# A change to a kernel

A Trainium2 kernel in raw Bass. Each change is traced through the code before it is run; then its result is given, and at the end why.

## The kernel

This version passes the check below. Parts that the changes do not touch are left out, as marked.

~~~python
from contextlib import ExitStack
import numpy as np
import concourse.bass as bass
from concourse import mybir
F32 = mybir.dt.float32
I32 = mybir.dt.int32
U32 = mybir.dt.uint32
BF16 = mybir.dt.bfloat16
F32R = mybir.dt.float32r
ALU = mybir.AluOpType
ACT = mybir.ActivationFunctionType
AX = mybir.AxisListType.X
P = 128
NB = 16
NT = 32
PHASES = (0, 7)
NEG = -1e30
TW = 11036
# ... lines 19 to 23 left out
L0F = [("gk", 16), ("gb", 16), ("w1", 1024), ("w3", 1024), ("w2", 2048), ("sw1", 128),
       ("sw3", 128), ("sw2", 128)]
L1F = [("phi", 2048), ("phib", 2048), ("phic", 16), ("ew", 8192)]
# ... lines 27 to 33 left out
L2F = [("wg", 16), ("w1", 2048), ("b1", 16), ("w3", 2048), ("b3", 16), ("w2", 2048), ("b2", 128)]
L3F = [("wg", 8), ("w1", 2048), ("w3", 2048), ("w2", 2048)]
PACKS = {"const": CONST, "mods": MODS, "l0a": L0A, "l0f": L0F, "l1f": L1F, "eb": EB, "sm": SM,
         "l2f": L2F, "l3f": L3F}
def width(spec):
    return sum(w for _, w in spec)
class Chain:
    def __init__(self, sem):
        self.sem, self.n = sem, 0
    def then(self, inst):
        inst.then_inc(self.sem, 1)
        self.n += 1
        return self.n
    def hold(self, e):
        if self.n:
            e.wait_ge(self.sem, self.n)
class Sig:
    def __init__(self, sem, base):
        self.sem, self.base = sem, base
    def __call__(self, v):
        return self.sem, self.base + v
def past(e, sig, v):
    if v > 0:
        e.wait_ge(sig.sem, sig.base + v)
def done(inst, sig, when=True):
    if when:
        inst.then_inc(sig.sem, 1)
class Region:
    def __init__(self, ap, width_):
        self.ap, self.w, self.at = ap, width_, 0
    def get(self, n):
        a = self.at
        self.at += n
        assert self.at <= self.w, (self.at, self.w)
        return self.ap[:, a:a + n]
    def many(self, n, w):
        return [self.get(w) for _ in range(n)]
def views(tile, spec, at=0):
    out = {}
    for n, w in spec:
        out[n] = tile[:, at:at + w]
        at += w
    return out
class K:
    pass
def sems(k, kind, **totals):
    out = {}
    for n, total in totals.items():
        key = f"{kind}_{n}"
        if key not in k.counted:
            k.counted[key] = [k.ctx.enter_context(k.nc.semaphore(key)), 0]
        sem, base = k.counted[key]
        out[n] = Sig(sem, base)
        k.counted[key][1] = base + total
    return out
def setup(nc, ctx, dram, out):
    k = K()
    k.nc, k.ctx, k.dram, k.out = nc, ctx, dram, out
    k.counted = {}
    sem = lambda n: ctx.enter_context(nc.semaphore(n))
    one = lambda n: Sig(sem(n), 0)
    k.cd, k.cp, k.ca, k.cq = (Chain(sem(f"s_{n}")) for n in ("dve", "pe", "act", "pool"))
    k.dsem = {n: sem(f"d_{n}") for n in list(PACKS) + ["x", "out"]}
# ... lines 97 to 102 stand in the diff
    k.W1 = sb("W1", width(L1F))
    k.W2 = sb("W2", width(L2F))
    k.W3 = sb("W3", width(SM))
    k.C_tile = sb("C", width(CONST))
    k.C = views(k.C_tile, CONST)
    k.modT = sb("modT", 4 * 96)
    k.gbbc = sb("gbbc", 2048)
# ... lines 110 to 114 left out
    k.s_aggr, k.s_h, k.s_turned, k.s_xn = one("s_aggr"), one("s_h"), one("s_turned"), one("s_xn")
    k.s_var, k.s_std = one("s_var"), one("s_std")
    k.s_row, k.s_rows = (one(f"s_gate_{n}") for n in ("row", "rows"))
    k.s_mexp, k.s_msT, k.s_mmm, k.s_mod = (one(f"s_mod_{n}") for n in ("exp", "sT", "mm", "mod"))
    k.n_stats = 0
    k.bank = [ctx.enter_context(nc.psum_tensor(f"ps{i}", [P, 512], F32)) for i in range(8)]
    return k
def load(k, e, name, tile):
    w = width(PACKS[name])
    e.dma_start(tile[:, 0:w], k.dram[name][:, :]).then_inc(k.dsem[name], 16)
def transpose(k, e, out, in_):
    return e.transpose(out, in_, k.C["ident"])
def stats(k, e, i):
    n = k.n_stats
    k.n_stats += 1
    st = k.st6[:, 6 * (n % 4):6 * (n % 4) + 6]
    past(e, k.s_aggr, n - 3)
    k.cd.then(e.bn_stats(st, k.X[:, i * 128:(i + 1) * 128]))
    k.cd.hold(e)
    e.bn_aggr(k.MV[:, 2 * i:2 * i + 2], st).then_inc(k.s_aggr.sem, 1)
# ... lines 135 to 138 left out
    r.at = width(MODS)
# ... lines 140 to 142 left out
    e.wait_ge(k.dsem["const"], 16)
    e.wait_ge(k.dsem["mods"], 16)
# ... lines 145 to 147 left out
    e.wait_ge(k.dsem["const"], 16)
# ... lines 149 to 155 left out
    e.wait_ge(k.dsem["const"], 16)
# ... lines 157 to 175 left out
    c.then(e.scalar_tensor_tensor(out=b, in0=g, scalar=-1.0, in1=g, op0=ALU.mult, op1=ALU.max))
# ... lines 177 to 182 left out
    g.l, g.no = l, no
# ... lines 184 to 192 left out
def gate_rows_act(k, g, e):
    for h in range(4):
        e.wait_ge(*k.s_row(4 * g.no + h + 1))
        e.activation(k.gbbc[:, 512 * h:512 * h + 512], k.bank[7 - h % 2][:, :], ACT.Copy).then_inc(k.s_rows.sem, 1)
def layernorm_plan(k, l, sub, no, region):
    n = K()
    n.no, n.s_c = no, 96 * l + 48 * sub
# ... lines 200 to 202 left out
    n0 = region.at
    n.xn = region.many(8, 128)
    region.at = n0
# ... lines 206 to 219 left out
def layernorm_pe(k, n, e, logits=None):
# ... lines 221 to 232 left out
    e.activation(n.v1, n.v1, ACT.Sqrt, bias=0.0, scale=1.0).then_inc(k.s_std.sem, 1)
# ... lines 234 to 241 left out
    a.l, a.w, a.t_w, a.no = l, w, t_w, no
    a.nG, a.HG, a.d, a.CH = 8, 8, 64, 4
    a.scale = a.d ** -0.5
# ... lines 245 to 259 left out
    a.Sb, a.Tb, a.Ob, a.side, a.acc = b_[0:3], b_[3:5], b_[5], b_[6], b_[7]
# ... lines 261 to 273 left out
        at = lambda lag: i - lag if 0 <= i - lag < a.units else None
# ... lines 275 to 341 left out
        g0 = 64 * (i // 2 % 2)
# ... lines 343 to 352 left out
    for i, at, odd, ahead, n in attention_rounds(a):
# ... lines 354 to 377 left out
    s, w, c_ = a.s, a.w, k.cd
# ... lines 379 to 385 left out
        rows = slice(64 * r, 64 * r + 64)
# ... lines 387 to 405 left out
                            a.side[:, 256:512].rearrange("p (t w) -> p t w", t=2), bv, ALU.add).then_inc(s["free"].sem, 1)
# ... lines 407 to 458 left out
    for i, at, odd, ahead, n in attention_rounds(a):
# ... lines 460 to 527 left out
    for i, at, odd, ahead, n in attention_rounds(a):
# ... lines 529 to 554 left out
        for at, c in ((0, 4), (512, 0)):
# ... lines 556 to 561 left out
    a.l, a.no, a.causal, a.w, a.t_w = l, no, causal, w, t_w
    a.scale = 8 ** -0.5
    a.slots = 4 * NB
    a.w1 = 128 if causal else 256
# ... lines 566 to 572 left out
    a.wo, a.msel, a.rows = R.get(128), R.get(4), [R.many(2, 32) for _ in range(2)]
# ... lines 574 to 736 left out
def heads_dve(k, a, e):
    s, w, c_ = a.s, a.w, k.cd
# ... lines 739 to 757 left out
    for step, n in heads_steps(a):
# ... lines 759 to 809 left out
        elif step in ("nat0", "nat1"):
# ... lines 811 to 814 left out
            o, free = heads_filled(a, e, step, n)
# ... lines 816 to 820 left out
        elif step == "wo":
            o, free = heads_filled(a, e, step, n)
            e.tensor_copy(a.wo, o[:, 0:128]).then_inc(free.sem, 1)
        elif step == "x":
            x = k.X[:, n * 256:n * 256 + 256]
            o, free = heads_filled(a, e, step, n)
# ... lines 827 to 831 left out
def heads_act(k, a, e):
# ... lines 833 to 836 left out
    for step, n in heads_steps(a):
        if step == "far":
            if n >= 2:
                e.wait_ge(*filled("pv", n - 2))
            for g in range(4):
                e.wait_ge(*s["far"](4 * n + g + 1))
                e.activation(a.PT[n % 2][:, 512 * g:512 * g + 256 + a.w1], a.far[g][:, 0:256 + a.w1], ACT.Exp, bias=0.0,
                             scale=a.scale).then_inc(s["exp"].sem, 1)
        elif step == "lat":
            if n >= 2:
                e.wait_ge(*filled("v", n - 2))
            o, free = heads_filled(a, e, step, n)
            e.activation(a.lats[n % 2][0:96, :], o[0:96, 0:256], ACT.Copy, bias=0.0, scale=1.0).then_inc(free.sem, 1)
        elif step in PARTS:
# ... lines 851 to 855 left out
            if a.causal:
                past(e, s["low"], m - 1)
                o, free = heads_filled(a, e, step, n)
# ... lines 859 to 864 left out
        elif step == "mt":
            past(e, s["far"], 16 * (n - 1))
            o, free = heads_filled(a, e, step, n)
            e.activation(a.mT[n % 2], o[:, 0:256], ACT.Copy, bias=0.0, scale=1.0).then_inc(free.sem, 1)
        elif step == "out":
# ... lines 870 to 873 left out
            o, free = heads_filled(a, e, step, n)
            e.activation(a.yT[n % 2], o[:, 0:256], ACT.Identity, bias=a.bga[:, n:n + 1],
                         scale=k.modT[:, 96 * a.l + 32 + n:96 * a.l + 33 + n]).then_inc(free.sem, 1)
        elif step == "back":
            if n >= 2:
                e.wait_ge(*filled("out", n - 2))
            o, free = heads_filled(a, e, step, n)
            e.activation(a.oc[n % 2], o[:, 0:256], ACT.Copy, bias=0.0, scale=1.0).then_inc(free.sem, 1)
def heads_pool(k, a, e):
    s = a.s
    e.wait_ge(*k.s_h(16 * a.no + 16))
    e.wait_ge(*a.t_w)
# ... lines 886 to 903 left out
                            channel_multiplier=-1).then_inc(s["kept"].sem, 1)
def v3(ap, n):
# ... lines 906 to 912 stand in the diff
            c.then(q.tensor_tensor(C4[:, :, e, 0:e], vals[:, :, 0:e], vals[:, :, e:e + 1].broadcast_to([P, NT, e]),
# ... lines 914 to 919 stand in the diff
    n = 8 if f.l == 3 else 16
    wg = f.w["gk"] if f.l == 0 else f.w["wg"]
    def batch(b):
        if b == 0:
            e.wait_ge(*f.ends[1])
        e.wait_ge(*k.s_h(16 * f.no + b + 1))
        for i in (2 * b, 2 * b + 1):
            done(e.matmul(k.bank[4][:, n * i:n * i + n], k.HT[:, 128 * i:128 * i + 128], wg, start=True, stop=True),
# ... lines 928 to 942 stand in the diff
    q.wait_ge(*f.s["gexp"](1))
    c.then(q.tensor_scalar(s, s, 1.0, None, ALU.add))
# ... lines 945 to 969 left out
    if l == 2:
        c.then(q.tensor_scalar(gr, gr, -1.0, None, ALU.add))
# ... lines 972 to 978 stand in the diff
    c.then(q.tensor_tensor(wt, m, rk, ALU.mult))
    c.hold(q)
# ... lines 981 to 984 left out
        c.hold(q)
    c.then(q.reciprocal(den, den))
# ... lines 987 to 1013 stand in the diff
    s, w, l, E = f.s, f.w, f.l, f.E
    for sem, v in f.ends:
# ... lines 1016 to 1035 stand in the diff
            e.matmul(k.bank[2 * (u % 2) + 1][:, :], w3, x, start=True, stop=True).then_inc(s["lifted"].sem, 1)
        if u >= 1:
# ... lines 1038 to 1064 stand in the diff
    gate_rows_act(k, f.gate, e)
    for sem, v in f.ends:
        e.wait_ge(sem, v)
    e.wait_ge(*s["comb"](1))
    for u in range(8 * E):
        x_e = u % E
# ... lines 1071 to 1087 stand in the diff
            x_e = u % E
            u_ = k.bank[2 * (u % 2) + 1]
# ... lines 1090 to 1142 stand in the diff
                    stats(k, e, 4 * B + 2 * hb)
                    stats(k, e, 4 * B + 2 * hb + 1)
def moe_pool(k, f, e):
# ... lines 1146 to 1152 stand in the diff
            o = f.ym[B % 2][:, 256 * hb:256 * hb + 256]
            e.wait_ge(*s["sum"](v + 1))
            past(e, s["tox"], B - 1)
            e.tensor_tensor(o.rearrange("p (t d) -> p t d", t=2),
                            f.acc[B % 2][:, 256 * hb:256 * hb + 256].rearrange("p (t d) -> p t d", t=2), g,
                            ALU.mult).then_inc(s["scaled"].sem, 1)
            x = k.X[:, 256 * b:256 * b + 256]
            e.wait_ge(*s["scaled"](3 * B + (3 if hb else 1)))
            e.tensor_tensor(x, x, o, ALU.add).then_inc(s["tox" if hb else "scaled"].sem, 1)
def pick_plan(k, l, no, gate, t_w, r):
    f = K()
    f.l, f.no, f.gate, f.t_w = l, no, gate, t_w
    f.w = views(k.W1, L3F)
    f.hrow, f.flat = k.hrow, k.out.rearrange("b t d -> (b t) d")
    f.S, f.Y, f.A, f.E0 = r.many(4, 256)
    f.sg, f.kk, f.t, f.cd, f.pr, f.thr, f.mx, f.need, f.c8, f.top = r.many(10, 8)
    f.two, f.run, f.dst, f.pre = r.many(4, 512)
# ... lines 1170 to 1176 left out
    f.sums, f.idx, f.wt = r.get(160), r.get(32), r.get(32)
    f.sil = r.many(3, 512)
    free = Region(k.W1[:, width(L3F):width(L1F)], width(L1F) - width(L3F))
    f.is_lo = [free.get(512).bitcast(BF16) for _ in range(8)]
    f.xT = free.many(2, 512)
    low = Region(k.W2, width(L2F))
    f.hx = low.get(4096)
    f.ys = low.many(2, 512)
    third = Region(k.W3, width(SM))
    f.h, f.xg = third.many(4, 512), third.many(3, 1024)
# ... lines 1187 to 1194 stand in the diff
def pick_rows(k, f, e):
# ... lines 1196 to 1205 stand in the diff
        i = 4 * g + j
        done(transpose(k, e, k.bank[g % 4][:, 128 * j:128 * j + 128], k.HT[:, 128 * i:128 * i + 128]), f.s["turned"], j == 3)
def pick_pe(k, f, e):
    s, w, banks = f.s, f.w, (k.bank[5], k.bank[6])
    for sem, v in f.ends:
        e.wait_ge(sem, v)
    e.wait_ge(*k.s_rows(4 * f.gate.no + 4))
    e.matmul(k.bank[7][:, 0:128], k.C["ones"], k.C["tri"], start=True, stop=True)
    e.matmul(k.bank[7][:, 128:256], k.C["tri"], k.C["ones"], start=True, stop=True).then_inc(s["numbers"].sem, 1)
# ... lines 1215 to 1219 left out
    e.matmul(banks[1][:, 0:8], k.C["ones"][0:8, :], f.top[0:8, :], start=True, stop=True).then_inc(s["answered"].sem, 1)
    pick_back(k, f, e, 2)
    pick_back(k, f, e, 3)
    for n in range(COUNTS):
        e.wait_ge(*s["asked"](n + 3))
        e.matmul(banks[n % 2][:, 0:8], k.C["ones"], f.c8, start=True, stop=True).then_inc(s["answered"].sem, 1)
# ... lines 1226 to 1229 left out
    e.matmul(banks[1][:, :], k.C["ones"], f.two, start=True, stop=True).then_inc(s["answered"].sem, 1)
# ... lines 1231 to 1233 left out
    for i in range(NT):
        one = f.is_lo[i % 8].rearrange("p (n e) -> p n e", e=8)
        e.wait_ge(*s["one"](i + 1))
        for x in range(8):
            done(e.matmul(k.bank[7][:, 20 * x:20 * x + 20], one[:, :, x], planes[:, :, i, :, x],
                          start=(i == 0 and x == 0), stop=(i == NT - 1 and x == 7)), s["found"], x == 7)
        if i == 8:
            e.wait_ge(*s["asked"](COUNTS + 4))
# ... lines 1242 to 1248 stand in the diff
                 s["turned"], j == 3)
        e.wait_ge(*s["taken"](x + 9))
        for u in (2 * x, 2 * x + 1):
            past(e, s["silu"], u - 1)
            e.matmul(k.bank[2 * (u % 2)][:, :], w["w1"][:, 128 * u:128 * u + 128], f.xT[x % 2], start=True,
                     stop=True).then_inc(s["gated"].sem, 1)
            past(e, s["hidden"], u - 1)
            e.matmul(k.bank[2 * (u % 2) + 1][:, :], w["w3"][:, 128 * u:128 * u + 128], f.xT[x % 2], start=True,
                     stop=True).then_inc(s["lifted"].sem, 1)
        e.wait_ge(*s["hidden"](2 * x + 2))
# ... lines 1259 to 1265 left out
def pick_act(k, f, e):
    s = f.s
    gate_rows_act(k, f.gate, e)
    for sem, v in f.ends:
        e.wait_ge(sem, v)
    def back(g):
        e.wait_ge(*s["turned"](g + 1))
        e.activation(f.hx[:, 512 * g:512 * g + 512], k.bank[g % 4][:, :], ACT.Copy, bias=0.0,
                     scale=1.0).then_inc(s["taken"].sem, 1)
# ... lines 1275 to 1279 left out
    e.activation(f.own, k.bank[7][:, 128:129], ACT.Copy, bias=0.0, scale=1.0).then_inc(s["numbered"].sem, 1)
# ... lines 1281 to 1283 left out
    e.activation(f.E0, f.E0, ACT.Exp, bias=0.0, scale=1.0).then_inc(s["gexp"].sem, 1)
    for g in range(2, 8):
        back(g)
    for x in range(8):
# ... lines 1288 to 1290 left out
        for u in (2 * x, 2 * x + 1):
            e.wait_ge(*s["gated"](u + 1))
            past(e, s["hidden"], u - 2)
            e.activation(f.sil[u % 3], k.bank[2 * (u % 2)][:, :], ACT.Silu, bias=0.0,
                         scale=1.0).then_inc(s["silu"].sem, 1)
def pick_dve(k, f, q):
    c_, s, banks = k.cd, f.s, (k.bank[5], k.bank[6])
    S, Y, A, E0 = f.S, f.Y, f.A, f.E0
    sg, kk, t, cd, pr, thr, mx, need, c8 = f.sg, f.kk, f.t, f.cd, f.pr, f.thr, f.mx, f.need, f.c8
    e_t = lambda ap: ap.rearrange("p (t e) -> p e t", e=8)
    over = lambda ap: ap.unsqueeze(1).broadcast_to([P, NT, 8])
    for sem, v in f.ends:
# ... lines 1303 to 1346 left out
    half = lambda ap: ap.rearrange("p (x c) -> p x c", x=2)
# ... lines 1348 to 1350 left out
    z, src, dst = 1, f.run, f.dst
    while z < NT:
# ... lines 1353 to 1356 left out
        src, dst = dst, src
# ... lines 1358 to 1363 left out
    B = f.slot
# ... lines 1365 to 1373 left out
    c_.then(q.scalar_tensor_tensor(out=Y, in0=Y, scalar=1.0, in1=B, op0=ALU.add, op1=ALU.mult))
# ... lines 1375 to 1385 left out
    at = lambda ap: ap.rearrange("p (t h e) -> p t h e", h=4, e=8)
# ... lines 1387 to 1422 left out
    for x in range(8):
        for u in (2 * x, 2 * x + 1):
            q.wait_ge(*s["silu"](u + 1))
            q.wait_ge(*s["lifted"](u + 1))
            past(q, s["down"], x - 1)
            q.tensor_tensor(f.h[u % 4], k.bank[2 * (u % 2) + 1][:, :], f.sil[u % 3], ALU.mult).then_inc(s["hidden"].sem, 1)
        q.wait_ge(*s["down"](x + 1))
        if x >= 2:
            q.wait_ge(f.d_add, 64 * (x - 1))
# ... lines 1432 to 1437 left out
def pick_pool(k, f, e):
    s, cp = f.s, k.cq
    r, back = f.rest, f.back
    e.wait_ge(*s["gexp"](1))
    src = f.E0
    for v in range(3):
        cp.then(e.tensor_copy(f.parts[v], src))
        cp.hold(e)
        if v < 2:
            cp.then(e.tensor_copy(back, f.parts[v]))
            cp.hold(e)
            cp.then(e.tensor_tensor(r, src, back, ALU.subtract))
            cp.hold(e)
            src = r
    e.nop().then_inc(s["split"].sem, 1)
    idx = f.idx.bitcast(U32)
    def fetch(n):
# ... lines 1455 to 1463 stand in the diff
    for x in range(8):
        e.wait_ge(*s["ys"](x + 1))
        if x:
            e.wait_ge(f.d_add, 64 * x)
        for j in range(4):
            e.indirect_dma_start(f.flat[:, :], bass.IndirectOffsetOnAxis(ap=idx[:, 4 * x + j:4 * x + j + 1], axis=0),
                                 f.ys[x % 2][:, 128 * j:128 * j + 128], None, compute_op=ALU.add).then_inc(f.d_add, 16)
# ... lines 1471 to 1474 left out
def soft_plan(k, no, *t_w):
    f = K()
    f.no, f.w, f.t_w = no, views(k.W1, L1F), t_w
# ... lines 1478 to 1484 left out
    f.E = r.many(2, 2048) + [f.yt, k.W2[:, 4096:6144]]
    f.bias, f.eighths = k.QK[0:16, 0:2048], k.QK[0:16, 2048:2176]
    r.at = n1
# ... lines 1488 to 1491 left out
    r.at = n1
    f.ET = [r.get(8192), f.w["ew"]]
    rw.at = 0
    f.dl, f.mT = rw.many(2, 512), rw.get(512)
    f.mb, f.yo, f.all = rw.many(2, 512), rw.many(2, 512), rw.many(2, 512)
    f.s1 = sems(k, "soft", turned=8, htok_a=4, htok_d=4, bias_a=1, bias_d=1, logits=4 * NT, taken=4 * NT, max=NT, slot=NT,
                shift=NT, exps=NT, inv=NT, soft=NT, gather=NT)
    f.s2 = sems(k, "soft", xt=1, turned=4, stats=1, std=1, norm=1, tanh=1, back=4, copied=4, y=4, yt=4)
    f.s3 = sems(k, "soft", turned=8, mT=8, sel=8, mb=8, logits=128, shift=128, exps=128, added=8, total=8, inv=16, soft=128,
                comb=128, gate=8, x=8)
# ... lines 1502 to 1505 left out
    for sem, v in f.t_w:
        e.wait_ge(sem, v)
def soft_pe(k, f, e):
    s, w, bank = f.s1, f.w, k.bank
# ... lines 1510 to 1527 left out
                         stop=True).then_inc(s["logits"].sem, 1)
# ... lines 1529 to 1551 left out
    turn = bank[7]
# ... lines 1553 to 1565 left out
        B, t = divmod(n, 16)
# ... lines 1567 to 1569 left out
                     stop=True).then_inc(s["logits"].sem, 1)
# ... lines 1571 to 1582 left out
                     start=(c == 0), stop=(c == 15)).then_inc(s["comb"].sem, 1)
# ... lines 1584 to 1594 left out
    s, w, bank, c_ = f.s1, f.w, k.bank, k.cd
    turn = bank[7]
# ... lines 1597 to 1636 left out
    e.tensor_scalar(f.sd, mv2[:, :, 1], 1e-5, None, ALU.add).then_inc(s["stats"].sem, 1)
# ... lines 1638 to 1654 left out
        B, t = divmod(n, 16)
# ... lines 1656 to 1679 left out
    s, w, bank = f.s1, f.w, k.bank
# ... lines 1681 to 1714 left out
        B, t = divmod(n, 16)
# ... lines 1716 to 1749 left out
        B, t = divmod(n, 16)
        E = f.ET[B % 2]
# ... lines 1752 to 1766 left out
    f.no, f.w, f.t_w = no, w, t_w
    r, r1, rw = Region(k.T, TW), Region(k.W1, width(L1F)), Region(k.W2, width(L2F))
    f.s = sems(k, "r1", **dict.fromkeys(("zero", "proj", "ra", "rd", "decay", "lev", "prod", "merge", "off",
        "ym", "yo", "st", "dx", "xm", "one", "rk", "var", "std"), 0))
# ... lines 1771 to 1785 left out
    for sem, v in f.t_w:
# ... lines 1787 to 1804 left out
    for B in range(9):
# ... lines 1806 to 1823 left out
        for j, (rows, c0, c1, a, b) in enumerate(parts):
# ... lines 1825 to 1920 left out
    for B in range(8):
# ... lines 1922 to 1934 left out
    bank = lambda i: k.bank[4 + (13 * B + i) % 3]
# ... lines 1936 to 1954 left out
    e.activation(d, d, ACT.Exp, scale=-1.0).then_inc(s["decay"].sem, 1)
# ... lines 1956 to 1993 left out
    for B in range(8):
# ... lines 1995 to 2005 left out
    w, s, c_ = f.w, f.s, k.cd
    x, dx = k.HT[:, 512 * B:512 * B + 512], f.dxa[B % 2]
    bank = lambda i: k.bank[4 + (13 * B + i) % 3]
# ... lines 2009 to 2030 left out
    s, c_ = f.s, k.cd
# ... lines 2032 to 2089 left out
    s, w, c_ = f.s2, f.w, k.cd
# ... lines 2091 to 2102 left out
    for B in range(10):
# ... lines 2104 to 2148 left out
def program(nc, dram, out, phases):
    ctx = ExitStack()
    with ctx:
        k = setup(nc, ctx, dram, out)
        d = {n: (s, 16) for n, s in k.dsem.items()}
        sm = views(k.W3, SM)
        mod = modulation_plan(k)
        r = lambda: Region(k.T, TW)
        ln = [None] * 8
        ln[0] = layernorm_plan(k, 0, 0, 0, r())
        a0 = attention_plan(k, 0, 0, views(k.W1, L0A), d["l0a"])
# ... lines 2160 to 2166 stand in the diff
        f1 = soft_plan(k, 3, d["l1f"], d["l0f"])
        ln[4] = layernorm_plan(k, 2, 0, 4, r())
        f2 = rwkv_plan(k, 4, sm, d["sm"], d["l1f"], d["l0f"])
        r1 = r()
        g2 = gate_rows_plan(k, 2, 1)
        ln[5] = layernorm_plan(k, 2, 1, 5, r1)
# ... lines 2173 to 2175 left out
        r1 = r()
        g3 = gate_rows_plan(k, 3, 2)
        ln[7] = layernorm_plan(k, 3, 1, 7, r1)
        f4 = pick_plan(k, 3, 7, g3, d["l3f"], r1)
# ... lines 2180 to 2182 left out
        def _(e):
            load(k, e, "const", k.C_tile)
            load(k, e, "mods", k.T)
            e.dma_start(k.X[:, :], dram["x"][:, :]).then_inc(k.dsem["x"], 16)
            load(k, e, "l0a", k.W1)
            load(k, e, "l0f", k.W2)
            e.wait_ge(*done_by(1))
# ... lines 2190 to 2195 stand in the diff
            e.wait_ge(*d["l0f"])
            load(k, e, "l2f", k.W2)
            e.wait_ge(*d["l1f"])
            load(k, e, "l3f", k.W1)
            e.wait_ge(*done_by(7))
            e.dma_start(out.rearrange("b (t p) d -> p (b t) d", p=128),
                        k.X[:, :].rearrange("p (i d) -> p i d", d=128)).then_inc(k.dsem["out"], 16)
            e.wait_ge(*d["l2f"])
# ... lines 2204 to 2210 stand in the diff
            modulation_pe(k, mod, e)
            layernorm_pe(k, ln[0], e)
# ... lines 2213 to 2219 stand in the diff
            soft_pe(k, f1, e)
            layernorm_pe(k, ln[4], e)
# ... lines 2222 to 2224 left out
            moe_pe(k, f3, e)
# ... lines 2226 to 2231 left out
        def _(e):
            modulation_dve(k, mod, e)
            e.wait_ge(*d["x"])
            for i in range(NT):
                stats(k, e, i)
# ... lines 2237 to 2243 stand in the diff
            soft_dve(k, f1, e)
            layernorm_dve(k, ln[4], e)
            rwkv_dve(k, f2, e)
            layernorm_dve(k, ln[5], e)
            moe_dve(k, f3, e)
# ... lines 2249 to 2251 left out
            pick_dve(k, f4, e)
        @block.scalar
        def _(e):
            modulation_act(k, mod, e)
# ... lines 2256 to 2262 stand in the diff
            soft_act(k, f1, e)
            layernorm_act(k, ln[4], e)
            rwkv_act(k, f2, e)
            layernorm_act(k, ln[5], e)
            moe_act(k, f3, e)
            layernorm_act(k, ln[6], e)
            heads_act(k, a3, e)
            layernorm_act(k, ln[7], e)
            pick_act(k, f4, e)
# ... lines 2272 to 2278 stand in the diff
            moe_pool(k, f3, e)
            heads_pool(k, a3, e)
            pick_pool(k, f4, e)
# ... lines 2282 to 2305 left out
    at = 0
# ... lines 2307 to 2327 left out
def _layouts(i):
    A = {n: np.asarray(v) for n, v in i.items()}
# ... lines 2330 to 2346 left out
    w2 = np.zeros((128, 8, 2, 128), np.float32)
# ... lines 2348 to 2380 left out
    w2 = A["L3_ffn_W2"].reshape(8, 128, 2, 128)
# ... lines 2382 to 2401 left out
~~~

## The check

Each version is built for the chip and then run in the instruction-level simulator with its race detector on. The run must end, and the outputs must be finite and agree with the reference within bounds. A version can fail by a data race, a semaphore race, a deadlock, NaN or inf, wrong values, a read of memory that it has not written, or a refusal by the build. The simulator fills memory that was never written with NaN and refuses most reads of bytes that still belong to an earlier tile. The race detector takes semaphore waits and drains, with what follows from them, as order. Queue order serves between TensorE's matmuls and transposes, except in the row-tile case below; on another engine it does not order a compute instruction's write after an earlier compute instruction's read, whatever the distance. It also counts as data races, when nothing orders them, two engines on one PSUM bank and 32-partition quadrant, reads included; two matmuls from different row tiles of one tiling mode into one bank and quadrant; and two Pool instructions in which different Q7 cores both read or both write the same 16 partitions, the cores being counted from each operand's start partition. A wait on an engine's compute instruction covers its earlier compute instructions. Most reads of SBUF or PSUM bytes last written under another tensor's name are refused, padding included.

## Change 1, to the kernel above

~~~diff
--- before.py
+++ after.py
@@ -97,6 +97,7 @@
     k.d_row, k.d_add = sem("d_row"), sem("d_add")
     k.d_in = [sem(f"d_in{i}") for i in range(3)]
     k.hrow = nc.dram_tensor("hrow_dram", (NB * 256, 256), F32, kind="Internal").ap()
+    k.crow = nc.dram_tensor("crow_dram", (16, NB * 256), F32, kind="Internal").ap()
     sb = lambda n, w: ctx.enter_context(nc.sbuf_tensor(n, [P, w], F32))
     k.X = sb("X", 4096)
     k.HT = sb("HT", 4096)
@@ -906,7 +907,7 @@
     return ap.rearrange("p (t e) -> p t e", e=n)
 def bc(ap, n):
     return ap.unsqueeze(len(ap.shape)).broadcast_to(list(ap.shape) + [n])
-def rank(c, q, vals, n, C, out):
+def rank(c, q, vals, n, C, out, between=None):
     C4 = C.rearrange("p (t e j) -> p t e j", e=n, j=n)
     for e in range(n):
         if e:
@@ -914,6 +915,8 @@
                                    ALU.is_ge))
         c.then(q.tensor_tensor(C4[:, :, e, e:n], vals[:, :, e:n], vals[:, :, e:e + 1].broadcast_to([P, NT, n - e]),
                                ALU.is_gt))
+        if between is not None and e % 3 == 2:
+            between()
     c.hold(q)
     c.then(q.tensor_reduce(out, C4, AX, ALU.add))
 def logits_pe(k, f, e):
@@ -928,15 +931,13 @@
                  f.s["logits"], i == NT - 1)
     return batch
 def gate_groups_plan(k, f, r, spare):
-    nc_ = 17 if f.l == 0 else 16
-    f.comb = v3(r.get(NT * nc_), nc_)
-    n0 = r.at
-    f.g = spare.get(512), spare.get(512), r.get(128), r.get(128), r.get(512), r.get(512), r.get(32), r.get(8192)
-    r.at = n0
+    f.comb = v3(r.get(NT * 16), 16)
+    f.g = (spare.get(512), spare.get(512), r.get(128), r.get(128), r.get(512), r.get(512), r.get(32),
+           r.get(4096).bitcast(BF16))
 def gate_groups_act(k, f, e):
     e.wait_ge(*f.s["logits"](1))
     e.activation(f.g[0], k.bank[4][:, 0:512], ACT.Exp, bias=0.0, scale=-1.0).then_inc(f.s["gexp"].sem, 1)
-def gate_groups_dve(k, f, q):
+def gate_groups_dve(k, f, q, between=None):
     c, l, w = k.cd, f.l, f.w
     s, m, g, gr, rk, wt, den, C = f.g
     s3, m3, g3, gr3, w3_, rk3 = v3(s, 16), v3(m, 16), v3(g, 4), v3(gr, 4), v3(wt, 16), v3(rk, 16)
@@ -972,7 +973,9 @@
         c.hold(q)
         c.then(q.tensor_tensor(m4, m4, bc(gr, 4), ALU.add))
         c.hold(q)
-    rank(c, q, m3, 16, C, rk3)
+    if between is not None:
+        between()
+    rank(c, q, m3, 16, C, rk3, between)
     c.hold(q)
     c.then(q.tensor_scalar(rk, rk, 4.0, None, ALU.is_lt))
     c.hold(q)
@@ -987,27 +990,150 @@
     c.hold(q)
     c.then(q.tensor_scalar(den, den, 2.5, None, ALU.mult))
     c.hold(q)
-    if l == 0:
-        c.then(q.memset(f.comb[:, :, 16:17], 1.0))
     q.tensor_tensor(f.comb[:, :, 0:16], w3_, bc(den, 16), ALU.mult).then_inc(f.s["comb"].sem, 1)
+FOLD_LAG = 5
+def fold_plan(k, l, no, gate, t_w, r):
+    f = K()
+    f.l, f.no, f.gate, f.t_w = l, no, gate, t_w
+    f.w = views(k.W2, L0F)
+    spare = k.W2[:, width(L0F):width(L2F)]
+    n0 = r.at
+    gate_groups_plan(k, f, r, Region(spare, spare.shape[1]))
+    free = Region(r.ap[:, n0 + 512:r.at], r.at - n0 - 512)
+    f.cB, f.t, f.cT = free.many(3, 512), free.many(2, 512), free.many(2, 512)
+    f.h, f.sg = r.many(FOLD_LAG + 2, 512), r.many(2, 512)
+    f.acc, f.turn = (k.bank[4], k.bank[5]), (k.bank[6], k.bank[7])
+    f.w2 = f.w["w2"].rearrange("p (x r d) -> p x r d", x=8, r=2)
+    f.crow = k.crow
+    f.s = sems(k, "f", logits=1, gexp=1, comb=1, gated=72, lifted=72, silu=72, hidden=72, down=72, sum=8, scaled=64, ct=8,
+               ctp=8, folded=1)
+    f.d_co, f.d_cb = k.d_row, k.d_in
+    f.ends = (k.s_h(16 * no + 16), t_w)
+    return f
+def fold_rows(k, f, e):
+    def put(g):
+        e.wait_ge(*f.s["ct"](g + 1))
+        e.dma_start(f.crow[:, 512 * g:512 * g + 512], f.cT[g % 2][0:16, :]).then_inc(f.d_co, 16)
+    put(0)
+    for B in range(8):
+        if B < 7:
+            put(B + 1)
+        e.wait_ge(f.d_co, 16 * min(B + 2, 8))
+        for x in range(8):
+            u = 8 * B + x
+            past(e, f.s["scaled"], u - 2)
+            for r in range(2):
+                e.dma_start(f.cB[u % 3][64 * r:64 * r + 64, :],
+                            f.crow[2 * x + r:2 * x + r + 1, 512 * B:512 * B + 512].broadcast_to([64, 512])).then_inc(
+                                f.d_cb[u % 3], 16)
+def fold_turns(u):
+    if u == FOLD_LAG:
+        return (0, 1)
+    B, x = divmod(u - FOLD_LAG, 9)
+    return (B + 1,) if x == 2 and 1 <= B < 7 else ()
+def fold_pe(k, f, e):
+    s, w = f.s, f.w
+    e.wait_ge(*f.t_w)
+    e.wait_ge(*k.s_h(16 * f.no + 16))
+    for u in range(72 + FOLD_LAG):
+        if u < 72:
+            B, x_e = divmod(u, 9)
+            x = k.HT[:, 512 * B:512 * B + 512]
+            w1 = w["sw1"] if x_e == 8 else w["w1"][:, 128 * x_e:128 * x_e + 128]
+            w3 = w["sw3"] if x_e == 8 else w["w3"][:, 128 * x_e:128 * x_e + 128]
+            past(e, s["silu"], u - 1)
+            e.matmul(k.bank[2 * (u % 2)][:, :], w1, x, start=True, stop=True).then_inc(s["gated"].sem, 1)
+            past(e, s["hidden"], u - 1)
+            e.matmul(k.bank[2 * (u % 2) + 1][:, :], w3, x, start=True, stop=True).then_inc(s["lifted"].sem, 1)
+        for g in fold_turns(u):
+            if g == 0:
+                e.wait_ge(*s["comb"](1))
+                e.wait_ge(*k.s_rows(4 * f.gate.no + 4))
+            past(e, s["ct"], g - 1)
+            for j in range(4):
+                done(transpose(k, e, f.turn[g % 2][0:16, 128 * j:128 * j + 128], f.comb[:, 4 * g + j, :]), s["ctp"], j == 3)
+        d = u - FOLD_LAG
+        if d >= 0:
+            B, x_e = divmod(d, 9)
+            hh = f.h[d % len(f.h)]
+            if x_e == 0:
+                past(e, s["sum"], B - 1)
+            if d == 0:
+                e.wait_ge(*s["folded"](1))
+            e.wait_ge(*(s["scaled"](8 * B + x_e + 1) if x_e < 8 else s["hidden"](d + 1)))
+            w2 = f.w2[:, x_e, 0] if x_e < 8 else w["sw2"]
+            for j in range(4):
+                done(e.matmul(f.acc[B % 2][:, 128 * j:128 * j + 128], hh[:, 128 * j:128 * j + 128], w2,
+                              start=(x_e == 0 and j == 0), stop=(x_e == 8 and j == 3)), s["down"], j == 3)
+def fold_act(k, f, e):
+    s = f.s
+    gate_groups_act(k, f, e)
+    gate_rows_act(k, f.gate, e)
+    for u in range(72):
+        e.wait_ge(*s["gated"](u + 1))
+        past(e, s["hidden"], u - 1)
+        e.activation(f.sg[u % 2], k.bank[2 * (u % 2)][:, :], ACT.Silu, bias=0.0, scale=1.0).then_inc(s["silu"].sem, 1)
+        for g in fold_turns(u):
+            e.wait_ge(*s["ctp"](g + 1))
+            if g > 1:
+                e.wait_ge(f.d_co, 16 * (g - 1))
+            e.activation(f.cT[g % 2][0:16, :], f.turn[g % 2][0:16, :], ACT.Copy, bias=0.0,
+                         scale=1.0).then_inc(s["ct"].sem, 1)
+def fold_dve(k, f, e):
+    s, c_ = f.s, k.cd
+    def hidden(u):
+        e.wait_ge(*s["silu"](u + 1))
+        e.wait_ge(*s["lifted"](u + 1))
+        past(e, s["down"], u + 1 - len(f.h))
+        e.tensor_tensor(f.h[u % len(f.h)], k.bank[2 * (u % 2) + 1][:, :], f.sg[u % 2], ALU.mult).then_inc(s["hidden"].sem, 1)
+    def scale(u):
+        B, x_e = divmod(u, 9)
+        if x_e == 8:
+            return
+        n = 8 * B + x_e
+        hh = f.h[u % len(f.h)]
+        e.wait_ge(f.d_cb[n % 3], 32 * (n // 3 + 1))
+        e.wait_ge(*s["hidden"](u + 1))
+        e.tensor_tensor(hh, hh, f.cB[n % 3], ALU.mult).then_inc(s["scaled"].sem, 1)
+    def end(B):
+        rows = lambda ap: ap.rearrange("p (b t d) -> p b t d", b=2, t=2)
+        g = k.gbbc[:, 256 * B:256 * B + 256].rearrange("p (b d) -> p b d", b=2).unsqueeze(2).broadcast_to([P, 2, 2, 128])
+        x, t = k.X[:, 512 * B:512 * B + 512], f.t[B % 2]
+        e.wait_ge(*s["down"](9 * B + 9))
+        e.wait_ge(*k.s_rows(4 * f.gate.no + 4))
+        e.tensor_tensor(rows(t), rows(f.acc[B % 2][:, :]), g, ALU.mult).then_inc(s["sum"].sem, 1)
+        e.wait_ge(*s["sum"](B + 1))
+        c_.then(e.tensor_tensor(x, x, t, ALU.add))
+        c_.hold(e)
+        for j in range(4):
+            stats(k, e, 4 * B + j)
+    early = iter(range(FOLD_LAG + 1))
+    gate_groups_dve(k, f, e, lambda: hidden(next(early)))
+    scale(0)
+    for u in range(FOLD_LAG + 1, 72 + FOLD_LAG + 2):
+        if u - FOLD_LAG < 72:
+            scale(u - FOLD_LAG)
+        if u < 72:
+            hidden(u)
+        B, x_e = divmod(u - FOLD_LAG - 1, 9)
+        if x_e == 0 and B:
+            end(B - 1)
+def fold_pool(k, f, e):
+    e.wait_ge(*f.t_w)
+    e.tensor_tensor(f.w2[:, :, 0], f.w2[:, :, 0], f.w2[:, :, 1], ALU.add).then_inc(f.s["folded"].sem, 1)
 def moe_plan(k, l, no, gate, t_w, r):
     f = K()
     f.l, f.no, f.gate, f.t_w = l, no, gate, t_w
-    f.w = views(k.W2, {0: L0F, 2: L2F}[l])
-    spare = k.W2[:, width(L0F):width(L2F)] if l == 0 else k.W1[:, width(L3F):width(L1F)]
+    f.w = views(k.W2, L2F)
+    spare = k.W1[:, width(L3F):width(L1F)]
     gate_groups_plan(k, f, r, Region(spare, spare.shape[1]))
+    r.at = 512
     f.sg, f.h, f.acc, f.ym = r.many(3, 512), r.many(3, 512), r.many(2, 512), r.many(2, 512)
-    if l == 0:
-        f.yb, f.E = [(k.bank[4], k.bank[5]), (k.bank[6], k.bank[7])], 9
-    else:
-        f.yb, f.E = [(k.bank[4],), (k.bank[5],), (k.bank[6],)], 16
-    f.cT = r.get(4096) if l == 2 else None
+    f.yb, f.E = k.bank[4:7], 16
+    f.cT = r.get(4096)
     u = 8 * f.E
-    totals = dict(logits=1, gexp=1, comb=1, gated=u, lifted=u, silu=u, hidden=u, half={0: 64, 2: 8}[l], down=u,
-                  sum=u + (8 if l == 2 else 0), scaled=24, tox=8)
-    if l == 2:
-        totals |= dict(ct=8, ctp=8)
-    f.s = sems(k, "f", **totals)
+    f.s = sems(k, "f", logits=1, gexp=1, comb=1, gated=u, lifted=u, silu=u, hidden=u, half=8, down=u, sum=u + 8, scaled=24,
+               tox=8, ct=8, ctp=8)
     f.ends = (k.s_h(16 * no + 16), t_w)
     return f
 def moe_pe(k, f, e):
@@ -1016,20 +1142,15 @@
         e.wait_ge(sem, v)
     e.wait_ge(*s["comb"](1))
     e.wait_ge(*k.s_rows(4 * f.gate.no + 4))
-    if l == 2:
-        for g in range(8):
-            past(e, s["ct"], g - 1)
-            for j in range(4):
-                done(transpose(k, e, k.bank[4 + g % 2][0:16, 128 * j:128 * j + 128], f.comb[:, 4 * g + j, :]), s["ctp"],
-                     j == 3)
+    for g in range(8):
+        past(e, s["ct"], g - 1)
+        for j in range(4):
+            done(transpose(k, e, k.bank[4 + g % 2][0:16, 128 * j:128 * j + 128], f.comb[:, 4 * g + j, :]), s["ctp"], j == 3)
     for u in range(8 * E + 1):
         if u < 8 * E:
             B, x_e = divmod(u, E)
             x = k.HT[:, 512 * B:512 * B + 512]
-            if l == 0 and x_e == 8:
-                w1, w3 = w["sw1"], w["sw3"]
-            else:
-                w1, w3 = w["w1"][:, 128 * x_e:128 * x_e + 128], w["w3"][:, 128 * x_e:128 * x_e + 128]
+            w1, w3 = w["w1"][:, 128 * x_e:128 * x_e + 128], w["w3"][:, 128 * x_e:128 * x_e + 128]
             past(e, s["silu"], u - 1)
             e.matmul(k.bank[2 * (u % 2)][:, :], w1, x, start=True, stop=True).then_inc(s["gated"].sem, 1)
             past(e, s["hidden"], u - 1)
@@ -1038,27 +1159,19 @@
             d = u - 1
             B, x_e = divmod(d, E)
             hh = f.h[d % 3]
-            v = d + (B + 1 if l == 2 else 0)
-            if l == 2 and x_e == 0:
+            v = d + B + 1
+            if x_e == 0:
                 past(e, s["sum"], v - 3)
                 e.wait_ge(*s["ct"](8))
                 for j in range(4):
                     i = 4 * B + j
-                    done(e.matmul(f.yb[(v - 1) % 3][0][:, 128 * j:128 * j + 128], f.cT[0:16, 128 * i:128 * i + 128],
+                    done(e.matmul(f.yb[(v - 1) % 3][:, 128 * j:128 * j + 128], f.cT[0:16, 128 * i:128 * i + 128],
                                   w["b2"][0:16, :], start=True, stop=True), s["half"], j == 3)
-            ys = f.yb[v % len(f.yb)]
-            two = l == 0 and x_e < 8
-            past(e, s["sum"], v - len(f.yb) + 1)
+            past(e, s["sum"], v - 2)
             e.wait_ge(*s["hidden"](d + 1))
             for j in range(4):
-                if two:
-                    o, rhs = ys[j // 2][:, 256 * (j % 2):256 * (j % 2) + 256], w["w2"][:, 256 * x_e:256 * x_e + 256]
-                else:
-                    o = ys[0][:, 128 * j:128 * j + 128]
-                    rhs = w["sw2"] if l == 0 else w["w2"][:, 128 * x_e:128 * x_e + 128]
-                m = e.matmul(o, hh[:, 128 * j:128 * j + 128], rhs, start=True, stop=True)
-                done(m, s["down"], j == 3)
-                done(m, s["half"], two and j == 1)
+                done(e.matmul(f.yb[v % 3][:, 128 * j:128 * j + 128], hh[:, 128 * j:128 * j + 128],
+                              w["w2"][:, 128 * x_e:128 * x_e + 128], start=True, stop=True), s["down"], j == 3)
 def moe_act(k, f, e):
     s, w, l, E = f.s, f.w, f.l, f.E
     gate_groups_act(k, f, e)
@@ -1071,17 +1184,16 @@
         e.wait_ge(*s["gated"](u + 1))
         past(e, s["hidden"], u - 2)
         e.activation(f.sg[u % 3], k.bank[2 * (u % 2)][:, :], ACT.Silu,
-                     bias=(w["b1"][:, x_e:x_e + 1] if l == 2 else 0.0), scale=1.0).then_inc(s["silu"].sem, 1)
+                     bias=w["b1"][:, x_e:x_e + 1], scale=1.0).then_inc(s["silu"].sem, 1)
 def moe_dve(k, f, e):
     s, w, l, E, c_ = f.s, f.w, f.l, f.E, k.cd
     for sem, v in f.ends:
         e.wait_ge(sem, v)
     gate_groups_dve(k, f, e)
     e.wait_ge(*s["comb"](1))
-    if l == 2:
-        for g in range(8):
-            e.wait_ge(*s["ctp"](g + 1))
-            e.tensor_copy(f.cT[0:16, 512 * g:512 * g + 512], k.bank[4 + g % 2][0:16, :]).then_inc(s["ct"].sem, 1)
+    for g in range(8):
+        e.wait_ge(*s["ctp"](g + 1))
+        e.tensor_copy(f.cT[0:16, 512 * g:512 * g + 512], k.bank[4 + g % 2][0:16, :]).then_inc(s["ct"].sem, 1)
     at = [None] * 4
     for u in range(8 * E + 1):
         if u < 8 * E:
@@ -1090,53 +1202,29 @@
             e.wait_ge(*s["silu"](u + 1))
             e.wait_ge(*s["lifted"](u + 1))
             past(e, s["down"], u - 2)
-            if l == 2:
-                e.scalar_tensor_tensor(out=f.h[u % 3], in0=u_[:, :], scalar=w["b3"][:, x_e:x_e + 1], in1=f.sg[u % 3],
-                                       op0=ALU.add, op1=ALU.mult).then_inc(s["hidden"].sem, 1)
-            else:
-                e.tensor_tensor(f.h[u % 3], u_[:, :], f.sg[u % 3], ALU.mult).then_inc(s["hidden"].sem, 1)
+            e.scalar_tensor_tensor(out=f.h[u % 3], in0=u_[:, :], scalar=w["b3"][:, x_e:x_e + 1], in1=f.sg[u % 3],
+                                   op0=ALU.add, op1=ALU.mult).then_inc(s["hidden"].sem, 1)
         if u >= 1:
             d = u - 1
             B, x_e = divmod(d, E)
             A = f.acc[B % 2]
-            v = d + (B + 1 if l == 2 else 0)
-            if l == 2 and x_e == 0:
+            v = d + B + 1
+            if x_e == 0:
                 e.wait_ge(*s["half"](B + 1))
                 past(e, s["tox"], B - 1)
-                e.tensor_copy(A, f.yb[(v - 1) % 3][0][:, :]).then_inc(s["sum"].sem, 1)
+                e.tensor_copy(A, f.yb[(v - 1) % 3][:, :]).then_inc(s["sum"].sem, 1)
                 at = [s["sum"](v)] * 4
-            ys = f.yb[v % len(f.yb)]
-            two = l == 0 and x_e < 8
-            for q in range(2 if two else 1):
-                for j in range(4):
-                    i = 4 * B + j
-                    if l == 0:
-                        c = f.comb[:, i, 2 * x_e + q:2 * x_e + q + 1] if x_e < 8 else f.comb[:, i, 16:17]
-                    else:
-                        c = f.comb[:, i, x_e:x_e + 1]
-                    a = A[:, 128 * j:128 * j + 128]
-                    if two:
-                        src = ys[j // 2][:, 256 * (j % 2) + 128 * q:256 * (j % 2) + 128 * q + 128]
-                        if q == 0 and j == 0:
-                            e.wait_ge(*s["half"](8 * B + x_e + 1))
-                        if q == 0 and j == 2:
-                            e.wait_ge(*s["down"](d + 1))
-                    else:
-                        src = ys[0][:, 128 * j:128 * j + 128]
-                        if j == 0:
-                            e.wait_ge(*s["down"](d + 1))
-                    end = j == 3 and q == (1 if two else 0)
-                    if x_e == 0 and q == 0 and l != 2:
-                        past(e, s["tox"], B - 1)
-                        m = e.tensor_scalar(a, src, c, None, ALU.mult)
-                    else:
-                        e.wait_ge(*at[j])
-                        m = e.scalar_tensor_tensor(out=a, in0=src, scalar=c, in1=a, op0=ALU.mult, op1=ALU.add)
-                    if end:
-                        m.then_inc(s["sum"].sem, 1)
-                        at[j] = s["sum"](v + 1)
-                    else:
-                        at[j] = (c_.sem, c_.then(m))
+            e.wait_ge(*s["down"](d + 1))
+            for j in range(4):
+                a, src = A[:, 128 * j:128 * j + 128], f.yb[v % 3][:, 128 * j:128 * j + 128]
+                e.wait_ge(*at[j])
+                m = e.scalar_tensor_tensor(out=a, in0=src, scalar=f.comb[:, 4 * B + j, x_e:x_e + 1], in1=a, op0=ALU.mult,
+                                           op1=ALU.add)
+                if j == 3:
+                    m.then_inc(s["sum"].sem, 1)
+                    at[j] = s["sum"](v + 1)
+                else:
+                    at[j] = (c_.sem, c_.then(m))
             if x_e == E - 1:
                 for hb in range(2):
                     e.wait_ge(*s["tox"](B + 1)) if hb else e.wait_ge(*s["scaled"](3 * B + 2))
@@ -1146,7 +1234,7 @@
     s, E, l = f.s, f.E, f.l
     e.wait_ge(*k.s_rows(4 * f.gate.no + 4))
     for B in range(8):
-        v = B * E + E - 1 + (B + 1 if l == 2 else 0)
+        v = B * E + E + B
         for hb in range(2):
             b = 2 * B + hb
             g = k.gbbc[:, 128 * b:128 * b + 128].unsqueeze(1).broadcast_to([P, 2, 128])
@@ -1187,8 +1275,8 @@
     f.s = sems(k, "f", logits=1, gexp=1, gated=16, lifted=16, silu=16, hidden=16, down=8)
     f.s |= sems(k, "p", asked=COUNTS + 4, answered=COUNTS + 4, shifted=1, numbers=1, numbered=1, turned=16, taken=16, split=1,
                 spread=1, one=NT, found=NT, place=1, ys=8)
-    f.d_row, f.d_add = k.d_row, k.d_add
-    f.d_in = k.d_in
+    f.d_row, f.d_add = Sig(k.d_row, 16 * 8), k.d_add
+    f.d_in = [Sig(k.d_in[i], 32 * len(range(i, 64, 3))) for i in range(3)]
     f.ends = (k.s_h(16 * no + 16), t_w)
     return f
 COUNTS = 32
@@ -1196,10 +1284,10 @@
     e.wait_ge(*k.s_rows(4 * f.gate.no + 4))
     for j in range(2):
         e.dma_start(f.hrow.rearrange("(b t p) d -> p b t d", t=2, p=128)[:, :, j, 128:256],
-                    k.gbbc[:, :].rearrange("p (b d) -> p b d", d=128)).then_inc(f.d_row, 16)
+                    k.gbbc[:, :].rearrange("p (b d) -> p b d", d=128)).then_inc(f.d_row.sem, 16)
     e.wait_ge(*f.s["taken"](8))
     e.dma_start(f.hrow.rearrange("(i p) d -> p i d", p=128)[:, :, 0:128],
-                f.hx.rearrange("p (i d) -> p i d", d=128)).then_inc(f.d_row, 16)
+                f.hx.rearrange("p (i d) -> p i d", d=128)).then_inc(f.d_row.sem, 16)
 def pick_back(k, f, e, g):
     past(e, f.s["taken"], g - 3)
     for j in range(4):
@@ -1242,7 +1330,7 @@
             e.matmul(k.bank[6][:, 0:8], k.C["ones"], f.c8, start=True, stop=True).then_inc(s["answered"].sem, 1)
     e.wait_ge(*s["place"](1))
     for x in range(8):
-        e.wait_ge(f.d_in[x % 3], 64 * (x // 3 + 1))
+        e.wait_ge(*f.d_in[x % 3](64 * (x // 3 + 1)))
         past(e, s["taken"], x + 7)
         for j in range(4):
             done(transpose(k, e, k.bank[6 + x % 2][:, 128 * j:128 * j + 128], f.xg[x % 3][:, 256 * j:256 * j + 128]),
@@ -1455,9 +1543,9 @@
         past(e, s["ys"], n - 2)
         for j in range(4):
             e.indirect_dma_start(f.xg[n % 3][:, 256 * j:256 * j + 256], None, f.hrow[:, :],
-                                 bass.IndirectOffsetOnAxis(ap=idx[:, 4 * n + j:4 * n + j + 1], axis=0)).then_inc(f.d_in[n % 3], 16)
+                                 bass.IndirectOffsetOnAxis(ap=idx[:, 4 * n + j:4 * n + j + 1], axis=0)).then_inc(f.d_in[n % 3].sem, 16)
     e.wait_ge(*s["place"](1))
-    e.wait_ge(f.d_row, 48)
+    e.wait_ge(*f.d_row(48))
     for x in range(3):
         fetch(x)
     e.wait_ge(k.dsem["out"], 16)
@@ -2160,7 +2248,7 @@
         r1 = r()
         g0 = gate_rows_plan(k, 0, 0)
         ln[1] = layernorm_plan(k, 0, 1, 1, r1)
-        f0 = moe_plan(k, 0, 1, g0, d["l0f"], r1)
+        f0 = fold_plan(k, 0, 1, g0, d["l0f"], r1)
         ln[2] = layernorm_plan(k, 1, 0, 2, r())
         a1 = heads_plan(k, 1, 2, True, dict(sm, wo=sm["wproj"], bo=sm["bproj"]), d["sm"])
         ln[3] = layernorm_plan(k, 1, 1, 3, r())
@@ -2190,6 +2278,7 @@
             load(k, e, "sm", k.W3)
             e.wait_ge(*d["l0a"])
             load(k, e, "l1f", k.W1)
+            fold_rows(k, f0, e)
             e.wait_ge(*f1.s1["gather"](NT))
             load(k, e, "eb", f1.eb)
             e.wait_ge(*done_by(5))
@@ -2204,7 +2293,7 @@
             e.wait_ge(*d["l3f"])
             pick_rows(k, f4, e)
             e.wait_ge(*d["out"])
-            e.wait_ge(k.d_row, 48)
+            e.wait_ge(*f4.d_row(48))
             e.wait_ge(k.d_add, 512)
         @block.tensor
         def _(e):
@@ -2213,7 +2302,7 @@
             attention_pe(k, a0, e)
             layernorm_pe(k, ln[1], e, logits_pe(k, f0, e))
             gate_rows_pe(k, g0, e)
-            moe_pe(k, f0, e)
+            fold_pe(k, f0, e)
             layernorm_pe(k, ln[2], e)
             heads_pe(k, a1, e)
             layernorm_pe(k, ln[3], e)
@@ -2237,7 +2326,7 @@
             layernorm_dve(k, ln[0], e, k.s_mod(1))
             attention_dve(k, a0, e)
             layernorm_dve(k, ln[1], e)
-            moe_dve(k, f0, e)
+            fold_dve(k, f0, e)
             layernorm_dve(k, ln[2], e)
             heads_dve(k, a1, e)
             layernorm_dve(k, ln[3], e)
@@ -2256,7 +2345,7 @@
             layernorm_act(k, ln[0], e)
             attention_act(k, a0, e)
             layernorm_act(k, ln[1], e)
-            moe_act(k, f0, e)
+            fold_act(k, f0, e)
             layernorm_act(k, ln[2], e)
             heads_act(k, a1, e)
             layernorm_act(k, ln[3], e)
@@ -2272,7 +2361,7 @@
         @block.gpsimd
         def _(e):
             attention_pool(k, a0, e)
-            moe_pool(k, f0, e)
+            fold_pool(k, f0, e)
             heads_pool(k, a1, e)
             soft_pool(k, f1, e)
             rwkv_pool(k, f2, e)
~~~

### Trace

1. The hunks, in order.
- `setup`: new DRAM tensor `crow_dram` (16, 4096), F32.
- `rank`: a `between` callback after e = 2, 5, 8, 11, 14.
- `gate_groups_plan`: comb always 16 wide; C becomes 4096 floats viewed as 8192 BF16; `r.at` is no longer reset.
- `gate_groups_dve`: callback before and inside `rank`; column 16 of comb is gone.
- New `fold_plan/rows/turns/pe/act/dve/pool`: banks 0-7, `cB`, `cT`, `t`, `h` (7), `sg` (2), counters `f_*`, and `d_row` and `d_in[0..2]` for DMAs.
- `moe_*`: the l == 0 arms are removed; `r.at = 512`.
- `pick_*`: `d_row` and `d_in` waits gain bases.
- `program`: layer 0 uses fold on every queue; `fold_rows` sits on the sync queue after the `l1f` load.

2. Space and overlap in `fold_plan`. From n0 the region gives 512 (comb), then 128+128+512+512+32+4096 = 5408, then 9 x 512 = 4608, in all 10528 of `TW` = 11036. So n0 must be at most 508. The printed lines of `layernorm_plan` put `region.at` back, so n0 = 0, which `r.at = 512` in `moe_plan` suits. `free` holds 7 x 512 = 3584 floats inside the 5408 of the gate scratch. Can `cT` or `cB` be written while C is still used? `cT` needs `ctp`, and PE waits `e.wait_ge(*s["comb"](1))` at g = 0; comb is the last DVE gate instruction. `cB` follows `ct`. `h` and `sg` lie beyond C. This closes.

3. C in BF16. The visible writers store `is_ge`/`is_gt` results, 0 or 1, exact in BF16, and `tensor_reduce` writes float32 `rk3`. Rank 16 covers 32*16*16 = 8192 elements, which fits. Other uses of C in the gate code are left out.

4. Callback count. One call before `rank` plus five inside makes 6, matching `iter(range(FOLD_LAG + 1))`, so `hidden(0..5)` run there. `hidden(5)` needs silu 6 and lifted 6. PE at u = 5 issues both before its turns, so the `comb` wait comes after them. ACT reaches silu 6 needing hidden 4. The start-up does not lock.

5. The maths of the fold. The zero-initialised `w2` of shape (128, 8, 2, 128) suggests a block layout, whose filling lines are left out. If rows 0-63 belong to expert 2x and 64-127 to 2x+1, adding the two r halves stacks them. `cB[64r:64r+64]` takes `crow[2x+r]`, and token column 512B+128j+p matches comb index 4B+j. PE waits `folded(1)` at d = 0, and Pool writes `f.w2[:, :, 0]` only after `l0f`. Consistent. The earlier Pool instructions of `attention_pool` are left out, so their core mapping cannot be compared.

6. First trips of the coefficient path. PE u = 5: `fold_turns(5)` is (0, 1); transposes go to banks 6 and 7 after `s_rows`, with ctp 1 and 2. ACT u = 5: silu 6, then ct 1 and ct 2. Sync: `put(0)` waits ct 1; at B = 0 `put(1)` waits ct 2; then `d_co` reaches 32, its full total, and broadcasts n = 0, 1, 2 go out, the later ones gated by `scaled(n-2)`. DVE `scale(0)` waits `d_cb[0]` at 32. PE d = 0 waits folded and scaled 1. Block 0 runs.

7. Slot reuse in block 0. `cB[n % 3]` is rewritten after `scaled(n-2)`, which is the read of n-3. `h[u % 7]` waits `down(u-6)`: hidden(7) needs down 1, issued by PE at u = 5, before lifted 8. `sg[u % 2]` waits hidden(u-1). PSUM banks 0/2 wait silu(u-1), banks 1/3 hidden(u-1). Two DMAs share `d_cb[n % 3]`, but both halves of n are awaited by 32*(n//3+1) before n+3 is issued. All close.

8. Is block 1's broadcast available when PE needs it? The sync loop at B = 1 first runs `put(B + 1)`, which is `put(2)`: `e.wait_ge(*f.s["ct"](g + 1))` with g = 2, so ct 3. Only afterwards does it issue n = 8..15. The queue stands at that wait.
Who raises ct to 3? ACT, when `fold_turns(u)` holds g = 2. `return (B + 1,) if x == 2 and 1 <= B < 7` needs B = 1 and x = 2, so u - 5 = 11 and u = 16. ACT there waits ctp 3, which PE gives in its own trip u = 16.

9. Can PE reach u = 16? At u = 13, d = 8 is the shared unit: it waits hidden 9 and closes block 0. At u = 14, d = 9 gives B = 1, x_e = 0, and PE waits `s["scaled"](8 * B + x_e + 1)` = scaled 9. Units 0..7 give 8 increments and unit 8 returns early, so the ninth comes from `scale(9)` with n = 8. DVE runs it in its loop trip u = 14 and waits `d_cb[2]` for 32*(8//3+1) = 96. On slot 2 the transfers are n = 2, 5, 8 at 32 each, so 96 needs n = 8. Sync has not issued n = 8; it waits for ct 3.

10. The circle: sync waits ct 3; ct 3 waits ctp 3 from PE u = 16; PE stands at u = 14 on scaled 9; scaled 9 waits `d_cb[2]` 96; that waits sync. Does another source raise any of these? Block 0 gives slot 2 only 64. In layer 0 `ct` is raised only in `fold_act`, and its earlier trips give 2. The counters start at base 0, since `d_in` is first used here and layer 0 is the first user of the `f_*` names. Nothing breaks the circle, and timing does not enter.

11. Remaining places. ACT's `d_co` wait of 16*(g-1) stands behind ctp 3 and is never reached. The `end` sequence: the last trip u = 78 gives divmod(72, 9) = (8, 0), so `end(7)` would run. The pick bases would be 8 x 16 = 128 for `d_row`, and 22 or 21 transfers x 32 for `d_in`, agreeing with 64 broadcasts of two DMAs. `moe_plan` for l = 2: 512+10*512+4096 = 9728, and v = d+B+1 as before. None acts before the stop.

12. Weighing. The circle of steps 8 to 10 is certain on every schedule, and block 0 before it shows no fault in the printed lines. The unseen points (other uses of C, Pool neighbours) are only possible. The forecast is that the kernel stops in block 1 of layer 0's feed-forward, with sync, PE, DVE and ACT waiting on each other.

Verdict before the run: it deadlocks (chance of passing: 2 in 100).

### Result

The version deadlocked.

~~~text
DeadlockException: Deadlock detected!
simulate(): machine quiescent with 40 timeline(s) still parked — deadlock:
  Core 0: PL is stuck at I-54861 (EventSemaphore, just before kernel.py:888): s_h (Sem121) is 32 and must be >= 48. ACT I-50235 (Activation, kernel.py:238) would add 1, but comes 128 instructions after I-50044, where ACT is stuck; 95 more instructions would add to it.
  Core 0: SP is stuck at I-88 (DMACopy, kernel.py:101
~~~

## Trying a fix

Steps 8 to 10 found this circle. The cut message shows its tail: PL waits for `s_h` 48 at 32, with ACT, which would raise it, stuck. A repair must issue block B's broadcasts before `put(B + 1)`; moving the put keeps `fold_turns` and its buffers.

~~~diff
--- before.py
+++ after.py
@@ -1017,7 +1017,5 @@
     put(0)
     for B in range(8):
-        if B < 7:
-            put(B + 1)
-        e.wait_ge(f.d_co, 16 * min(B + 2, 8))
+        e.wait_ge(f.d_co, 16 * (B + 1))
         for x in range(8):
             u = 8 * B + x
@@ -1027,4 +1025,6 @@
                             f.crow[2 * x + r:2 * x + r + 1, 512 * B:512 * B + 512].broadcast_to([64, 512])).then_inc(
                                 f.d_cb[u % 3], 16)
+            if x == 4 and B < 7:
+                put(B + 1)
 def fold_turns(u):
     if u == FOLD_LAG:
~~~

`ct` B+2 needs only broadcasts up to 8B+1, and the put now follows 8B+4, so the circle opens. Each put follows a wait for all earlier ones, which also orders its increment behind those that ACT's `d_co` wait counts. The total stays 128. Left over are faults the stop may have hidden: Pool neighbours, and `d_in` shared by sync and Pool DMAs. These are unseen rather than likely. Chance of passing: 80 in 100.

The patched version stopped with an error in the simulator.

~~~text
RuntimeError: Attempt to update semaphore #117 d_in0 in software dma but it must start at 0 and instead its value is 704
~~~

### A second try, on top of the first

The run went past the first circle, so that fault is gone and another that it hid now shows. `d_in0` (semaphore 117) holds 704 when a software DMA first updates it, where 0 is required. The 704 is the fold's own total: slot 0 serves n = 0, 3, ..., 63, which is 22 broadcasts of two DMAs at 16. They are issued on the sync queue; `fetch` in `pick_pool` then raises the same semaphore from Pool. The line at fault is `f.d_co, f.d_cb = k.d_row, k.d_in`; a base in `Sig` shifts the waits but not the held value. `d_in` must stay with Pool, base 0. The broadcasts need three other semaphores used by sync DMAs: the finished loads `const`, `x` and `l0a`, each at 16, serve without allocating more. `d_row` is raised by sync DMAs alone and keeps its base.

~~~diff
--- before.py
+++ after.py
@@ -1008,5 +1008,5 @@
     f.s = sems(k, "f", logits=1, gexp=1, comb=1, gated=72, lifted=72, silu=72, hidden=72, down=72, sum=8, scaled=64, ct=8,
                ctp=8, folded=1)
-    f.d_co, f.d_cb = k.d_row, k.d_in
+    f.d_co, f.d_cb = k.d_row, [Sig(k.dsem[n], 16) for n in ("const", "x", "l0a")]
     f.ends = (k.s_h(16 * no + 16), t_w)
     return f
@@ -1024,5 +1024,5 @@
                 e.dma_start(f.cB[u % 3][64 * r:64 * r + 64, :],
                             f.crow[2 * x + r:2 * x + r + 1, 512 * B:512 * B + 512].broadcast_to([64, 512])).then_inc(
-                                f.d_cb[u % 3], 16)
+                                f.d_cb[u % 3].sem, 16)
             if x == 4 and B < 7:
                 put(B + 1)
@@ -1093,5 +1093,5 @@
         n = 8 * B + x_e
         hh = f.h[u % len(f.h)]
-        e.wait_ge(f.d_cb[n % 3], 32 * (n // 3 + 1))
+        e.wait_ge(*f.d_cb[n % 3](32 * (n // 3 + 1)))
         e.wait_ge(*s["hidden"](u + 1))
         e.tensor_tensor(hh, hh, f.cB[n % 3], ALU.mult).then_inc(s["scaled"].sem, 1)
@@ -1277,5 +1277,5 @@
                 spread=1, one=NT, found=NT, place=1, ys=8)
     f.d_row, f.d_add = Sig(k.d_row, 16 * 8), k.d_add
-    f.d_in = [Sig(k.d_in[i], 32 * len(range(i, 64, 3))) for i in range(3)]
+    f.d_in = [Sig(k.d_in[i], 0) for i in range(3)]
     f.ends = (k.s_h(16 * no + 16), t_w)
     return f
~~~

Pool now meets `d_in` at 0, and the waits on `d_in` return to 64 * (x // 3 + 1). The broadcasts count from 16 on semaphores whose single load has landed before `ct` 1, so their increments follow those that the waits for 16 count. Left-out waits on these three are likely for 16 as well. The risk is a wrong value or a race after the stopping point, in the coefficients or in `pick_pool`. Chance of passing: 85 in 100.

The patched version passed the check.

The passing run confirms both cures under this check, though not on a chip; no run tested the semaphore hunk without the reordering. The first put no longer overlaps the second, and later ones start after the broadcast of x = 4; the coefficient path is kept. "A repair must issue block B's broadcasts before `put(B + 1)`" is too strong: by the try's own count at most those up to 8B+1 have to precede it.

## Why change 1 failed

The deciding rule for the first fault comes from the code: each queue stands at an unmet wait, and what stands behind that wait cannot help to meet it. A chip would hang too, since no increment outside the circle can satisfy these waits; a chip was not run. Before the change no such wait existed: layer 0 scaled from `f.comb` on DVE, and the sync queue carried no coefficients.

The second fault has its own rule, which the simulator enforces: a semaphore that a software DMA updates has to be at 0 at its first such update. The Trainium skill's page "DMA: Bandwidth & Descriptors" likewise asks for a dedicated semaphore at 0 at first DMA use. Before the change only the gathers of `pick_pool` raised `d_in`, so it was still at 0 there. Bases in `Sig` correct what a wait expects and leave the stored count as it is. The three load semaphores now used had their first use at 0 and are raised by sync DMAs. They are not dedicated to the broadcasts: the patch relies on each load having landed before the first broadcast, and on waits in left-out lines that only the passing run vouches for.

The trace in hindsight. The forecast of a deadlock was right, and steps 8 to 10 decided it; their counts hold on recounting.

Step 4 is wrong in one detail: of silu 6 and lifted 6, PE raises only lifted 6. It also issues gated 6, from which ACT raises silu 6, so the step's conclusion stands.

Step 11 named no second fault. Its pick bases were counted rightly and matched the waits, but it did not ask what value a software DMA would find in `d_in`, and the next run stopped there. It also left ACT's `d_co` wait as unreached; the patched version runs it, and it passes.

Step 3 left open the other uses of C, and step 5 the filling of `w2` and Pool's earlier instructions, all on left-out lines. The deadlock did not settle these; the patched version passed with those parts unchanged, so none of them made this check fail.

To carry over. When a DMA queue both forwards the next block's data and feeds the current block, check that the wait for the next block's data does not stand ahead of transfers its producer needs. Trace the first block where the producer runs inside the loop (here B = 1), since the start-up blocks get their turns early. When a semaphore gains a new user, check also what value its later users find in it and which kind of DMA raises it: a base repairs the waits only.
